# A change to a kernel

A Trainium2 kernel in raw Bass. Each change is traced through the code before it is run; then its result is given, and at the end why.

## The inputs

From the reference program:

~~~python
kernel_name = 'mk_perceiver_d1_seqx_r4_7f30c4'
~~~

The reference program's inputs, by name, type and shape:

~~~text
x: float32 [16, 64, 256]
ctx_1024: float32 [16, 1024, 256]
L0_xattn_cos: float32 [1024, 32]
L0_xattn_sin: float32 [1024, 32]
L0_xattn_ln_lat_g: float32 [256]
L0_xattn_ln_lat_b: float32 [256]
L0_xattn_ln_ctx_g: float32 [256]
L0_xattn_ln_ctx_b: float32 [256]
L0_xattn_Wq: float32 [256, 1024]
L0_xattn_Wkv: float32 [256, 2048]
L0_xattn_Wo: float32 [1024, 256]
L0_xattn_bo: float32 [256]
L0_attn_Wqkv: float32 [768, 256]
L0_attn_bqkv: float32 [768]
L0_attn_Wout: float32 [256, 256]
L0_attn_bout: float32 [256]
L0_attn_proj: float32 [16, 16, 64]
L0_ffn_Wg: float32 [256, 8]
L0_ffn_W1: float32 [8, 256, 1024]
L0_ffn_b1: float32 [8, 1024]
L0_ffn_W2: float32 [8, 1024, 256]
L0_ffn_b2: float32 [8, 256]
~~~

## The kernel

This version passes the check below. Parts that the changes do not touch are left out, as marked.

~~~python
from contextlib import ExitStack
import numpy as np
import concourse.bass as bass
from concourse import mybir
F32 = mybir.dt.float32
F32R = mybir.dt.float32r
U32 = mybir.dt.uint32
I32 = mybir.dt.int32
ALU = mybir.AluOpType
ACT = mybir.ActivationFunctionType
P = 128
B, N, D = 16, 64, 256
S = 1024
H, DH = 16, 64
HALF = DH // 2
INNER = H * DH
KC = D // P
PAIRS = H // 2
ST = S // P
TOK = B * N
TT = TOK // P
STEPS = B * PAIRS
TILES = B * ST
# ... lines 24 to 27 left out
F = 1024
FT = F // P
E = 8
# ... lines 31 to 33 left out
EARLY_TILES = 5
# ... lines 35 to 41 left out
def build(nc, x, ctx_1024, cos, sin, lat_g, lat_b, ctx_g, ctx_b, Wq, Wkv, Wo, bo, Wqkv, bqkv, Wout, bout, proj,
          Wg, W1, b1, W2, b2, out):
    with ExitStack() as ctx:
        def sem(name):
            return ctx.enter_context(nc.semaphore(name))
        def sb(name, shape, dt=F32, scope=ctx):
            return scope.enter_context(nc.sbuf_tensor(name, shape, dt))
        ident = sb("ident", [P, P])
        consts = sb("consts", [P, 8])
        vecs = sb("vecs", [P, 2, KC])
# ... lines 52 to 56 left out
        raw = sb("raw", [P, 2, ST, D])
# ... lines 58 to 61 left out
        vec_rows2 = sb("vec_rows2", [E * FT + 4, P])
        vecs2 = sb("vecs2", [P, E * FT + 4])
# ... lines 64 to 67 left out
        ones = sb("ones", [P, P])
        iota = sb("iota", [P, GT])
        before = sb("before", [P, TT + 1, E])
# ... lines 71 to 84 left out
        with ExitStack() as first:
# ... lines 86 to 96 left out
            latT = sb("latT", [P, KC, TOK], F32, first)
# ... lines 98 to 105 left out
        xl = raw[:, 1]
        qo = sb("qo", [P, PAIRS, TOK], F32, xattn)
        xattn.close()
        wqkv_raw = raw[:, 1, 0:6]
# ... lines 110 to 129 left out
        wo = sb("wo", [P, PAIRS, D], F32, lin)
# ... lines 131 to 169 left out
        bank = ctx.enter_context(nc.psum_tensor("bank", [P, 8, 512], F32))
        flat = bank[:].rearrange("p a b -> p (a b)")
        psK, psS = flat[:, 0:1024], flat[:, 1024:2048]
        psZ, psT, psZT, psO = bank[:, 4], bank[:, 5], bank[:, 6], (bank[:, 7, 0:N], bank[:, 6, D:D + N])
        heads = bank[:, 2:4].rearrange("p h (t n) -> p h t n", n=N)
        pr_by_head = pr[:].rearrange("p (t h n) -> p h t n", h=2, n=N)
# ... lines 176 to 192 stand in the diff
        b1_done = sem("b1_done")
        den_done, attT_ps, attT_done, w_ps, x1b_done, x2_done = (sem(n) for n in ("den_done", "attT_ps", "attT_done", "w_ps", "x1b_done", "x2_done"))
        xfT_ps, xfT_done, logit_ps, logit_done = (sem(n) for n in ("xfT_ps", "xfT_done", "logit_ps", "logit_done"))
        top_done, gap_done, gap_exp, gate_done = (sem(n) for n in ("top_done", "gap_done", "gap_exp", "gate_done"))
        second_done = sem("second_done")
        pick_done, row_done, upto_done = sem("pick_done"), sem("row_done"), sem("upto_done")
        xs_ps, xsT_done, h_ps, relu_done, e_ps, gb2_done, ys_done = (
            sem(n) for n in ("xs_ps", "xsT_done", "h_ps", "relu_done", "e_ps", "gb2_done", "ys_done"))
# ... lines 201 to 207 stand in the diff
        bn_done, stats_done, var_done, rstd_done, xhat_done = sem("bn_done"), sem("stats_done"), sem("var_done"), sem("rstd_done"), sem("xhat_done")
        xT_ps, ct_hi_done, ct_lo_done, x_hi_done, x_lo_done = sem("xT_ps"), sem("ct_hi_done"), sem("ct_lo_done"), sem("x_hi_done"), sem("x_lo_done")
        k_ps, kw_done, ku_done, kr_done = sem("k_ps"), sem("kw_done"), sem("ku_done"), sem("kr_done")
        sw_ld = [sem(f"sw_ld{i}") for i in range(2)]
        qs_done = sem("qs_done")
        s_ps, exp_done, clamp_done, p_hi_done, p_lo_done = sem("s_ps"), sem("exp_done"), sem("clamp_done"), sem("p_hi_done"), sem("p_lo_done")
        z_ps, rz_done, zn_done, zt_ps, zts_done, o_ps, o_half, o_done = (
            sem(n) for n in ("z_ps", "rz_done", "zn_done", "zt_ps", "zts_done", "o_ps", "o_half", "o_done"))
        y_ps, y_done, out_st, bo_ld, x2_ld, xbo_done = (sem(n) for n in ("y_ps", "y_done", "out_st", "bo_ld", "x2_ld", "xbo_done"))
# ... lines 217 to 219 left out
        def there(j):
            return 0 <= j < STEPS
        def expert_of(eng, g):
            return eng.value_load(group_expert[0:1, g:g + 1], min_val=0, max_val=E - 1)
        def place(j):
            return (j // PAIRS) % 2, j % PAIRS
        def hT(g, f):
# ... lines 227 to 234 stand in the diff
        @block.sync
        def _(sp):
            def ctx_rows(b):
# ... lines 238 to 240 left out
            for i in range(2):
                half = slice(i * TT // 2, (i + 1) * TT // 2)
                sp.dma_start(xl[:, half], x.rearrange("b n d -> (b n) d").rearrange("(t p) d -> p t d", p=P)[:, half]).then_inc(x_ld[i], 16)
# ... lines 244 to 247 left out
            sp.dma_start(raw[:, 0], ctx_rows(0)).then_inc(ctx_ld[0], 16)
# ... lines 249 to 252 left out
            sp.wait_ge(latT_ps, TT)
            sp.dma_start(raw[:, 1], ctx_rows(1)).then_inc(ctx_ld[1], 16)
            sp.wait_ge(fill_done, 2)
            sp.dma_start(x_slots[E * TOK:, :], fill[:]).then_inc(fill_st, 16)
            for r in range(KC):
                for h in range(2):
                    sp.dma_start(wout_raw[:, r, h * P:(h + 1) * P].rearrange("p (g d) -> p g d", d=AD),
                                 Wout[r * P:(r + 1) * P, :].rearrange("p (g h d) -> p h g d", h=2, d=AD)[:, h]).then_inc(wout_ld, 16)
            sp.dma_start(vec_rows2[0:E * FT, :], b1.rearrange("e (f p) -> (e f) p", p=P)).then_inc(vec2_ld, 16)
            sp.dma_start(vec_rows2[E * FT:, :], bqkv[0:2 * D].rearrange("(r p) -> r p", p=P)).then_inc(vec2_ld, 16)
            sp.dma_start(wg[:], Wg.rearrange("(k p) e -> p k e", p=P)).then_inc(misc_ld, 16)
            sp.wait_ge(feat_w_zero, 1)
            for h in range(AH):
                r = h % 8 * AD
                sp.dma_start(feat_w[r:r + AD, h // 8, h % 2 * AM:(h % 2 + 1) * AM], proj[h]).then_inc(proj_ld, 16)
            def step(j):
                if there(j + 2):
                    i = j % 2
                    wait(sp, kw_done, j + 3)
                    for r in range(4):
                        to, of = r * HALF, (r ^ 1) * HALF
                        sp.dma_start(ksw[to:to + HALF, i], kw[of:of + HALF, i]).then_inc(sw_ld[i], 16)
                if j >= 0 and there(j):
                    o = j % 2 * N
                    sp.dma_start(x_slots[j * N:(j + 1) * N, :], fill[o:o + N, :]).then_inc(fill_st, 16)
                if j % PAIRS == 1 and there(j + 15):
                    p, n = j // PAIRS % 2, j // PAIRS + 2
                    wait(sp, xT_ps, ST * (n - 1))
                    wait(sp, x_lo_done, ST * (n - 1))
                    sp.dma_start(raw[:, p], ctx_rows(n)).then_inc(ctx_ld[p], 16)
            for j in range(-2, 0):
# ... lines 284 to 303 stand in the diff
            def second_weights(e):
                sp.dma_start(w2_all[:, e:e + 2], W2[e:e + 2].rearrange("e (f p) d -> p e f d", p=P)).then_inc(w2_ld, 16)
            def accumulate_from(t):
                sp.wait_ge(x2_done, t + 1)
                sp.dma_start(acc[t * P:(t + 1) * P, :], raw[:, 0, t]).then_inc(acc_st, 16)
                if t == 0:
                    sp.dma_start(acc[TOK:, :], raw[:, 0, t]).then_inc(acc_st, 16)
# ... lines 311 to 315 left out
            sp.dma_start(b2_all[:], b2.partition_broadcast(P)).then_inc(b2_ld, 16)
# ... lines 317 to 326 left out
            sp.wait_ge(scattered, 16 * TOPK * EARLY_TILES)
# ... lines 328 to 332 left out
            sp.wait_ge(h_ps, FT // 2)
# ... lines 334 to 348 left out
        def _(pool):
# ... lines 350 to 377 left out
            def step(j):
                if there(j + 1):
                    i = (j + 1) % 2
                    wait(pool, ku_done, j + 2)
                    wait(pool, clamp_done, j + 1)
                    pool.wait_ge(sw_ld[i], ((j + 1) // 2 + 1) * 64)
                    pool.tensor_tensor(kr[:, i], kr[:, i], ksw[:, i], ALU.add).then_inc(kr_done, 1)
                if there(j + 7):
                    b, t = place(j + 7)
                    wait(pool, x_hi_done, j + 8)
                    pool.tensor_tensor(x_lo[:, b, t], raw[:, b, t], x_hi[:, b, t, 0:D].bitcast(F32), ALU.subtract).then_inc(x_lo_done, 1)
                if ST <= j + 12 and there(j + 12):
                    i = (j + 12) % 2
                    wait(pool, stats_done, j + 13)
                    pool.tensor_tensor(ve[:, i:i + 1], mv[:, i, 1:2], consts[:, 3:4], ALU.add).then_inc(var_done, 1)
                    wait(pool, var_done, j + 13)
                    pool.tensor_tensor(rstd[:, i:i + 1], ve[:, i:i + 1], consts[:, 2:3], ALU.pow).then_inc(rstd_done, 1)
# ... lines 395 to 446 left out
            def add_rows(g):
# ... lines 448 to 450 left out
                pool.indirect_dma_start(acc, bass.IndirectOffsetOnAxis(ap=result_no[:, g % 2:g % 2 + 1], axis=0), ys[:, g % 2], None,
                                        compute_op=ALU.add).then_inc(ys_st, 16)
# ... lines 453 to 458 left out
        def _(act):
            for f, tab in enumerate((ctab, stab)):
                act.wait_ge(tab_ps, f + 1)
                act.copy(tab[:], (psK, psS)[f]).then_inc(tab_done, 1)
            act.wait_ge(vec_ps, 1)
            act.copy(vecs[:].rearrange("p v k -> p (v k)"), psZ[:, 0:2 * KC]).then_inc(vec_done, 1)
            def lat_turned(t):
# ... lines 466 to 473 stand in the diff
                act.wait_ge(wk_ld, 16)
                act.copy(wk_hi[:, k], wk_raw[:, k]).then_inc(wk_hi_done, 1)
            def step(j):
                if there(j - 3):
                    wait(act, o_ps, j - 2)
                    wait(act, o_done, j - 3)
                    act.copy(o_part[:], psO[1]).then_inc(o_half, 1)
                if there(j):
                    wait(act, s_ps, j + 1)
                    wait(act, p_lo_done, j)
                    act.activation(pr_by_head, heads, ACT.Exp, scale=SCALE).then_inc(exp_done, 1)
                if there(j + 7):
                    b, t = place(j + 7)
                    if t == 0:
                        wait(act, z_ps, j + 7 - PAIRS)
                    wait(act, xhat_done, j + 8)
                    act.copy(x_hi[:, b, t, 0:D], raw[:, b, t]).then_inc(x_hi_done, 1)
                if there(j - 2):
                    i = j % 2
                    wait(act, rz_done, j - 1)
                    wait(act, zt_ps, j - 2)
                    act.activation(zn[:], psZ[:, 0:D], ACT.Identity, scale=rz[:, i:i + 1]).then_inc(zn_done, 1)
                if there(j):
                    i = j % 2
                    wait(act, clamp_done, j + 1)
                    wait(act, z_ps, j - 1)
                    act.copy(p_hi[:, i], pr[:]).then_inc(p_hi_done, 1)
                if there(j + 10):
                    b, t = place(j + 10)
                    wait(act, xT_ps, j + 11)
# ... lines 504 to 509 stand in the diff
                    act.copy(zts[:], psZT[:, 0:D]).then_inc(zts_done, 1)
            def queries(g, c):
                act.wait_ge(q_ps, PAIRS * c + g + 1)
# ... lines 513 to 528 stand in the diff
            queries(4, 1)
            step(-1)
            queries(6, 1)
            def weights_turned(n):
# ... lines 533 to 553 stand in the diff
                    last = act.activation(qkT[:, t % 2, r], bank[:, 7, r * P:(r + 1) * P], ACT.Identity, bias=vecs2[:, E * FT + r:E * FT + r + 1])
                last.then_inc(qk_done, 1)
            def features(t):
                act.wait_ge(f_ps, t + 1)
                for x_, to in enumerate((feat_q, feat_k)):
                    act.activation(to[:, t % 2], bank[:, 0:4, x_ * 2 * P:(x_ + 1) * 2 * P].rearrange("p r (b c) -> p r b c", b=2), ACT.Relu).then_inc(f_done, 1)
            def attention_turned(t):
# ... lines 561 to 563 left out
                act.copy(attT[:, t % 2].rearrange("p b c -> p (b c)"), bank[:, 5, 0:D]).then_inc(attT_done, 1)
            def input_turned(t):
                act.wait_ge(xfT_ps, t + 1)
                act.copy(xfT[:, t % 2], bank[:, 5, D:2 * D]).then_inc(xfT_done, 1)
# ... lines 568 to 570 left out
            def second_rows(t):
                act.wait_ge(xn_done[1], t + 1)
                act.copy(xn_all[:, 1, t, 0:D], xn_all[:, 0, t, 0:D]).then_inc(second_done, 1)
# ... lines 574 to 584 left out
            def bias_of(g):
                e = expert_of(act, g)
                act.copy(b1_now[:, g % 2], vecs2[:, bass.ds(e * FT, FT)]).then_inc(b1_done, 1)
# ... lines 588 to 610 left out
            act.wait_ge(relu_done, FT)
            bias_of(2)
            for g in range(2, GROUPS):
                if g + 1 < GROUPS:
                    if g == EARLY - 1:
                        act.wait_ge(group_done, 3)
                    act.wait_ge(relu_done, FT * g)
# ... lines 618 to 620 left out
        def _(dve):
# ... lines 622 to 626 left out
            for f in range(2):
                for r in range(4):
                    o = crep[:, f, :, r * HALF:(r + 1) * HALF]
                    last = dve.tensor_scalar(o, cs_raw[:, f], -1.0 if f == 1 and r % 2 == 1 else 1.0, None, ALU.mult)
            last.then_inc(crep_done, 1)
            for t in range(TT):
                if t % (TT // 2) == 0:
                    dve.wait_ge(x_ld[t // (TT // 2)], 16)
                dve.bn_stats(xl_st6[:, t], xl[:, t]).then_inc(xl_bn, 1)
                dve.wait_ge(xl_bn, t + 1)
                dve.bn_aggr(xl_mom[:, t], xl_st6[:, t]).then_inc(xl_stats, 1)
# ... lines 638 to 643 stand in the diff
                dve.tensor_tensor(wk_lo[:, k], wk_raw[:, k], wk_hi[:, k].bitcast(F32), ALU.subtract).then_inc(wk_lo_done, 1)
            def outputs(j):
                if there(j):
                    col = j // PAIRS * N
                    wait(dve, o_half, j + 1)
                    dve.tensor_tensor(qo[:, j % PAIRS, col:col + N], psO[0], o_part[:], ALU.add).then_inc(o_done, 1)
# ... lines 650 to 653 left out
            def step(j):
                if there(j + 11):
                    b, t = place(j + 11)
                    wait(dve, rstd_done, j + 12)
                    dve.scalar_tensor_tensor(out=raw[:, b, t], in0=raw[:, b, t], scalar=moments_of(j + 11)[0], in1=ctx_scale[:],
                                             op0=ALU.subtract, op1=ALU.mult).then_inc(scaled, 1)
                if j < STEPS:
                    outputs(j - 3)
                if there(j):
                    wait(dve, exp_done, j + 1)
                    dve.tensor_scalar(pr[:], pr[:], LOW, HIGH, ALU.max, ALU.min).then_inc(clamp_done, 1)
                if there(j + 11):
                    b, t = place(j + 11)
                    wait(dve, scaled, j + 12)
                    dve.scalar_tensor_tensor(out=raw[:, b, t], in0=raw[:, b, t], scalar=moments_of(j + 11)[1], in1=ctx_shift[:],
                                             op0=ALU.mult, op1=ALU.add).then_inc(xhat_done, 1)
                if ST <= j + 12 and there(j + 12):
# ... lines 671 to 673 left out
                    dve.bn_stats(bst[:, (j + 12) % 2], raw[:, b, t]).then_inc(bn_done, 1)
                if there(j + 2):
# ... lines 676 to 678 left out
                    dve.tensor_tensor(kw[:, i], psK, stab[:], ALU.mult).then_inc(kw_done, 1)
# ... lines 680 to 683 left out
                if there(j + 2):
                    i = j % 2
                    dve.tensor_tensor(kr[:, i], psK, ctab[:], ALU.mult).then_inc(ku_done, 1)
                if there(j + 10):
# ... lines 688 to 690 left out
                    dve.tensor_tensor(ct_lo[:, b, :, cols], psT[:, 0:D].rearrange("p (k c) -> p k c", k=KC),
                                      ct_hi[:, b, :, cols].bitcast(F32), ALU.subtract).then_inc(ct_lo_done, 1)
# ... lines 693 to 701 left out
                if j >= 0 and j % PAIRS == PAIRS - 2 and there(j + 2):
                    queries(j // PAIRS + 1)
            dve.wait_ge(ctx_ld[0], 16)
            for t in range(ST):
                dve.bn_stats(xl_st6[:, t], raw[:, 0, t]).then_inc(bn_done, 1)
                dve.wait_ge(bn_done, t + 1)
                dve.bn_aggr(xl_mom[:, t], xl_st6[:, t]).then_inc(stats_done, 1)
            dve.wait_ge(affine_ld, 32)
            step(-11)
# ... lines 711 to 722 stand in the diff
            step(-2)
            half_queries(3)
            step(-1)
            half_queries(5)
            half_queries(7)
            dve.wait_ge(q_act, PAIRS + 4)
            dve.wait_ge(q_dve, 4)
            def moments(c, t):
                dve.bn_stats(st6[:, c, t], raw[:, 0, t]).then_inc(l_bn[c], 1)
                dve.wait_ge(l_bn[c], t + 1)
                dve.bn_aggr(mom[:, c, t], st6[:, c, t]).then_inc(l_stats[c], 1)
            def normalise(c, t):
# ... lines 735 to 739 left out
                dve.tensor_scalar(to, raw[:, 0, t], mom[:, c, t, 0:1], rsd[:, c, t:t + 1], ALU.subtract, ALU.mult).then_inc(xn_done[c], 1)
            def projected(t):
                dve.wait_ge(y_ps, t + 1)
                dve.tensor_tensor(raw[:, 0, t], y_bank(t), raw[:, 0, t], ALU.add).then_inc(y_done, 1)
                dve.wait_ge(y_done, t + 1)
                moments(0, t)
            def values(t):
                if t == 0:
                    dve.wait_ge(misc_ld, 32)
# ... lines 749 to 755 left out
            def masked(t):
                dve.wait_ge(am_ps, t + 1)
                for h in range(2):
                    dve.tensor_tensor(am[:, t % 2, h], bank[:, h].rearrange("p (g c) -> p g c", g=APAIRS),
                                      mask[:].unsqueeze(1).to_broadcast([P, APAIRS, N]), ALU.mult).then_inc(am_done, 1)
# ... lines 761 to 778 left out
            def gating(t):
# ... lines 780 to 792 left out
                dve.tensor_tensor(picked[:, t], pick[:, 0, t], pick[:, 1, t], ALU.add).then_inc(chosen, 1)
# ... lines 794 to 796 left out
                dve.tensor_tensor(before[:, t + 1], before[:, t], picked[:, t], ALU.add).then_inc(prefix_done, 1)
            def gates(t):
                dve.wait_ge(gap_exp, t + 1)
                dve.tensor_scalar(gate[:, 0, t:t + 1], gate[:, 1, t:t + 1], 1.0, None, ALU.add).then_inc(gate_done, 1)
# ... lines 801 to 803 left out
                dve.tensor_tensor(xn_all[:, 1, t, D + 1:D + 2], gate[:, 1, t:t + 1], xn_all[:, 0, t, D + 1:D + 2], ALU.mult).then_inc(row_done, 1)
            def slots(t):
                gates(t)
                dve.wait_ge(rank_ps, t + 1)
                dve.tensor_tensor(of_slot[:, t], bank[:, 7, 0:E], slot_0[:], ALU.add).then_inc(slot_step, 1)
                dve.wait_ge(slot_step, 3 * t + 1)
                dve.tensor_tensor(slot_of[:, t], pick[:, :, t], of_slot[:, t].unsqueeze(1).to_broadcast([P, TOPK, E]), ALU.mult).then_inc(slot_step, 1)
                dve.wait_ge(slot_step, 3 * t + 2)
                dve.tensor_reduce(slot_f[:, :, t], slot_of[:, t], mybir.AxisListType.X, ALU.add).then_inc(slot_step, 1)
                dve.wait_ge(slot_step, 3 * t + 3)
                dve.tensor_copy(slot[:, :, t], slot_f[:, :, t]).then_inc(slot_done, 1)
            def constants():
                dve.wait_ge(o_ps, STEPS)
# ... lines 817 to 823 left out
                dve.tensor_scalar(slot_0[:], iota[:, 0:E], float(TOK), -1.0, ALU.mult, ALU.add)
                dve.tensor_scalar(group_steps[:], iota[:, 0:TOK // ROWS], float(ROWS), None, ALU.mult)
                dve.tensor_scalar(group_full[:], iota[:, 0:TOK // ROWS], float(ROWS), float(ROWS), ALU.mult, ALU.add)
                for k in range(TOPK):
                    dve.scalar_tensor_tensor(out=xn_all[:, k, :, D], in0=iota[:, 0:TT], scalar=float(P), in1=numbers[:].to_broadcast([P, TT]),
# ... lines 829 to 846 stand in the diff
                k = TOK // ROWS
                ranks = iota[:, 0:n].unsqueeze(2).to_broadcast([P, n, E])
# ... lines 849 to 851 left out
                dve.tensor_reduce(n_exp[:, 0], n_over[:], mybir.AxisListType.X, ALU.add).then_inc(count_done, 1)
                dve.wait_ge(count_done, done + 2)
                if early is not None:
                    dve.tensor_tensor(n_exp[:, 0], n_exp[:, 0], early, ALU.add).then_inc(count_done, 1)
                    done += 1
                    dve.wait_ge(count_done, done + 2)
                dve.tensor_tensor(n_upto[:], n_exp[:, 0].unsqueeze(1).to_broadcast([P, E, E]), upto[:], ALU.mult).then_inc(count_done, 1)
                dve.wait_ge(count_done, done + 3)
                dve.tensor_reduce(n_exp[:, 1], n_upto[:], mybir.AxisListType.X, ALU.add).then_inc(count_done, 1)
# ... lines 861 to 864 left out
                dve.tensor_reduce(group_f[:, 0:n], group_cmp[:, 0:n], mybir.AxisListType.X, ALU.add).then_inc(count_done, 1)
                dve.wait_ge(count_done, done + 7)
                dve.tensor_scalar(group_expert[:, first:first + n], group_f[:, 0:n], float(E - 1), None, ALU.min).then_inc(group_done, 1)
            def group_rows(first, n, done, early=None):
# ... lines 869 to 872 left out
                if early is not None:
                    dve.tensor_tensor(n_exp[:, 2], n_exp[:, 2], early, ALU.add).then_inc(count_done, 1)
                    done += 1
                    dve.wait_ge(count_done, done + 2)
                dve.scalar_tensor_tensor(out=n_exp[:, 3], in0=n_exp[:, 2], scalar=-float(ROWS), in1=slot_0[:], op0=ALU.mult, op1=ALU.add).then_inc(count_done, 1)
                dve.tensor_scalar(group_r[:, 0:n], iota[:, 0:n], float(ROWS), 1.0 - E * TOK, ALU.mult, ALU.add).then_inc(count_done, 1)
                dve.wait_ge(count_done, done + 4)
                dve.tensor_tensor(group_v[:, 0:n], group_r[:, 0:n].unsqueeze(2).to_broadcast([P, n, E]),
                                  n_exp[:, 3].unsqueeze(1).to_broadcast([P, n, E]), ALU.add).then_inc(count_done, 1)
                dve.wait_ge(count_done, done + 5)
                dve.tensor_tensor(group_v[:, 0:n], group_v[:, 0:n], group_in[:, 0:n], ALU.mult).then_inc(count_done, 1)
                dve.wait_ge(count_done, done + 6)
                dve.tensor_reduce(group_r[:, 0:n], group_v[:, 0:n], mybir.AxisListType.X, ALU.add).then_inc(count_done, 1)
# ... lines 886 to 892 stand in the diff
                dve.tensor_scalar(n_exp[:, 4], n_exp[:, 1], float(EARLY), None, ALU.min).then_inc(count_done, 1)
                dve.wait_ge(count_done, 15)
                dve.scalar_tensor_tensor(out=n_exp[:, 5], in0=n_exp[:, 2], scalar=float(EARLY), in1=n_exp[:, 4], op0=ALU.min, op1=ALU.subtract).then_inc(count_done, 1)
            for s in range(TT):
# ... lines 897 to 899 left out
                if s == EARLY_TILES + 2:
# ... lines 901 to 916 left out
            def rows_turned(g):
                dve.wait_ge(xs_ps, g + 1)
                dve.tensor_copy(xsT[:, g % 2], bank[:, 2, 0:D].rearrange("p (k c) -> p k c", k=KC)).then_inc(xsT_done, 1)
# ... lines 920 to 923 left out
            def second_bias(g):
                if g == 0:
                    dve.wait_ge(b2_ld, 16)
                e = expert_of(dve, g)
                dve.tensor_scalar(gb2[:, g % 2], b2_all[:, bass.ds(e, 1)].rearrange("p o d -> p (o d)"), xs[:, g % XB, D + 1:D + 2], None, ALU.mult).then_inc(gb2_done, 1)
            def weighted_rows(g):
                dve.wait_ge(gb2_done, g + 1)
                dve.wait_ge(e_ps, g + 1)
                dve.scalar_tensor_tensor(out=ys[:, g % 2], in0=bank[:, 4, 0:D], scalar=xs[:, g % XB, D + 1:D + 2], in1=gb2[:, g % 2],
                                         op0=ALU.mult, op1=ALU.add).then_inc(ys_done, 1)
# ... lines 934 to 943 left out
            gating(TT - 1)
            second_bias(1)
# ... lines 946 to 952 stand in the diff
            second_bias(2)
            numbers_of(2)
# ... lines 955 to 963 left out
        def _(pe):
            pe.wait_ge(ident_done, 2)
            pe.wait_ge(crep_done, 1)
            for f in range(2):
                for t in range(ST):
                    last = pe.transpose((psK, psS)[f][:, t * P:(t + 1) * P], crep[:, f, t], ident[:])
                last.then_inc(tab_ps, 1)
            pe.wait_ge(vec_ld, 32)
# ... lines 972 to 981 stand in the diff
                    b, g = place(j)
                    wait(pe, kr_done, j + 1)
                    wait(pe, exp_done, j)
                    if g == 0:
                        pe.wait_ge(qs_done, j // PAIRS + 1)
                    for t in range(ST):
                        for c in range(2):
                            at = t * P + c * N
                            for h in range(2):
# ... lines 991 to 996 stand in the diff
                    wait(pe, ku_done, j + 2)
                    if g == 0:
                        wait(pe, ct_lo_done, j + 2 + PAIRS)
                    for c in range(2):
                        cols = slice(c * 512, (c + 1) * 512)
# ... lines 1002 to 1005 left out
                if there(j + 10):
                    b, t = place(j + 10)
                    wait(pe, xhat_done, j + 11)
                    wait(pe, ct_lo_done, j + 10)
# ... lines 1010 to 1015 stand in the diff
                    wait(pe, o_done, j - 2)
                    for k in range(KC):
                        last = pe.transpose(psZT[:, k * P:(k + 1) * P], zn[:, k * P:(k + 1) * P], ident[:])
# ... lines 1019 to 1022 left out
                if there(j - 1):
# ... lines 1024 to 1027 left out
                    if g == 0:
                        wait(pe, x_lo_done, j - 1 + PAIRS)
# ... lines 1030 to 1035 left out
                if there(j - 2):
# ... lines 1037 to 1039 left out
                    for k in range(KC):
                        for r in range(2):
                            rows = slice(r * DH, (r + 1) * DH)
                            for h in range(2):
                                last = pe.matmul(psO[r][h * DH:(h + 1) * DH], wv[rows, k, g * P + h * DH:g * P + (h + 1) * DH],
                                                 zts[rows, k * P + h * N:k * P + (h + 1) * N], start=(k == 0), stop=(k == KC - 1))
                    last.then_inc(o_ps, 1)
            def queries(g, c):
# ... lines 1048 to 1053 stand in the diff
                    pe.wait_ge(q_act, g - 3)
                if c == 1:
                    before_act, before_dve = ((7, 0), (8, 0), (8, 0), (9, 0), (9, 1), (10, 1), (10, 2), (11, 2))[g]
# ... lines 1057 to 1059 left out
                for k in range(KC):
                    last = pe.matmul(q_bank(g, c), wq_raw[:, k, g * P:(g + 1) * P], latT[:, k, c * 512:(c + 1) * 512], start=(k == 0), stop=(k == KC - 1))
                last.then_inc(q_ps, 1)
            for t in range(TT // 2):
                turn_lat(t)
            pe.wait_ge(vec_done, 1)
            for g in range(PAIRS):
# ... lines 1067 to 1078 stand in the diff
            pe.wait_ge(consts_done, 1)
            step(-2)
            queries(3, 1)
            queries(4, 1)
            step(-1)
# ... lines 1084 to 1086 left out
            pe.wait_ge(q_act, PAIRS + 4)
            pe.wait_ge(q_dve, 4)
            def weights_turned(n):
# ... lines 1090 to 1107 stand in the diff
                    last = pe.matmul(y_bank(t), qo[:, g, t * P:(t + 1) * P], wo[:, g], start=(g == 0), stop=(g == PAIRS - 1))
                if end == PAIRS:
                    last.then_inc(y_ps, 1)
            def turn(t):
                pe.wait_ge(xn_done[0], t + 1)
                if t == 0:
                    pe.wait_ge(lw_done, 8)
                for k in range(KC):
                    last = pe.transpose(bank[:, 5, k * P:(k + 1) * P], xn[:, t % 2, k * P:(k + 1) * P], ident[:])
# ... lines 1117 to 1132 stand in the diff
                pe.wait_ge(xnT_done, t + 1)
                if t == 0:
                    pe.wait_ge(o_done, STEPS)
                if t >= 3:
                    pe.wait_ge(slot_step, 3 * (t - 3) + 1)
                for r in range(4):
                    for k in range(KC):
                        last = pe.matmul(bank[:, 7, r * P:(r + 1) * P], wqkvT[:, k, r * P:(r + 1) * P], xnT[:, t % 2, k], start=(k == 0), stop=(k == KC - 1))
                last.then_inc(qk_ps, 1)
            def values(t):
# ... lines 1143 to 1145 left out
                    pe.wait_ge(x2_done, t - 1)
                for k in range(KC):
                    last = pe.matmul(bank[:, 6, 0:D], xnT[:, t % 2, k], wqkvT[:, k, 2 * D:3 * D], start=(k == 0), stop=(k == KC - 1))
# ... lines 1149 to 1155 stand in the diff
                    pe.wait_ge(att_done, t)
                pe.wait_ge(qk_done, t + 1)
                for x_ in range(4):
                    for r in range(4):
                        rows = slice(r * HALF, (r + 1) * HALF)
                        last = pe.matmul(bank[:, r, x_ * P:(x_ + 1) * P], feat_w[rows, x_ % 2], qkT[rows, t % 2, x_], start=True, stop=True)
                last.then_inc(f_ps, 1)
            def products(t):
                pe.wait_ge(f_done, 2 * (t + 1))
                for g in range(APAIRS):
                    for b in range(2):
                        for h in range(2):
                            rows, cols = slice(h * AM, (h + 1) * AM), slice(b * N, (b + 1) * N)
                            last = pe.matmul(bank[cols, h, g * N:(g + 1) * N], feat_k[rows, t % 2, g % 4, g // 4, cols], feat_q[rows, t % 2, g % 4, g // 4, cols],
                                             start=True, stop=True)
                last.then_inc(am_ps, 1)
# ... lines 1172 to 1199 left out
            def logits(t):
# ... lines 1201 to 1203 left out
                if t:
                    pe.wait_ge(slot_step, 3 * (t - 1) + 1)
# ... lines 1206 to 1208 left out
            def rank(t):
# ... lines 1210 to 1213 left out
                pe.matmul(bank[:, 7, 0:E], ones[:], before[:, t], start=False, stop=True, skip_group_check=True).then_inc(rank_ps, 1)
            for s in range(TT):
# ... lines 1216 to 1221 left out
                if s + 2 < TT:
                    project_heads(s + 2, 0, 4)
                if 0 <= s - 2:
                    logits(s - 2)
# ... lines 1226 to 1240 stand in the diff
                    turn(s + 1)
                weighted(s)
            def rows_turned(g):
# ... lines 1244 to 1246 left out
                for k in range(KC):
                    last = pe.transpose(bank[:, 2, k * P:(k + 1) * P], xs[:, g % XB, k * P:(k + 1) * P], ident[:])
                last.then_inc(xs_ps, 1)
            def hidden(g, first, end):
# ... lines 1251 to 1253 left out
                for f in range(first, end):
                    if f % 2 == 0 and g * FT + f >= 6:
                        pe.wait_ge(relu_done, g * FT + f - 4)
# ... lines 1257 to 1260 left out
            def rows_out(g):
# ... lines 1262 to 1267 left out
                for f in range(FT):
                    pe.wait_ge(relu_done, FT * g + f + 1)
# ... lines 1270 to 1277 left out
            hidden(0, 0, FT // 2)
            project(TT - 1)
            rank(TT - 2)
            hidden(0, FT // 2, FT)
            rows_turned(1)
            rows_out(0)
            turn_input(TT - 1)
            hidden(1, 0, FT // 2)
            logits(TT - 1)
# ... lines 1287 to 1293 stand in the diff
            rows_out(2)
            pe.wait_ge(group_done, 4)
            rows_turned(3)
            for g in range(EARLY, GROUPS):
                hidden(g, 0, FT)
# ... lines 1299 to 1323 left out
~~~

## The check

Each version is built for the chip and then run in the instruction-level simulator with its race detector on. The run must end, and the outputs must be finite and agree with the reference within bounds. A version can fail by a data race, a semaphore race, a deadlock, NaN or inf, wrong values, a read of memory that it has not written, or a refusal by the build. The simulator fills memory that was never written with NaN and refuses most reads of bytes that still belong to an earlier tile.

## Change 1, to the kernel above

~~~diff
--- before.py
+++ after.py
@@ -176,17 +176,18 @@
         wq_ld, wk_ld, wv_ld, wo_ld, cs_ld, vec_ld, affine_ld = (sem(n) for n in ("wq_ld", "wk_ld", "wv_ld", "wo_ld", "cs_ld", "vec_ld", "affine_ld"))
         x_ld = [sem(f"x_ld{i}") for i in range(2)]
         ctx_ld = [sem(f"ctx_ld{i}") for i in range(2)]
-        vec2_ld, wout_ld, wqkv_ld, misc_ld, b2_ld, proj_ld = (sem(n) for n in ("vec2_ld", "wout_ld", "wqkv_ld", "misc_ld", "b2_ld", "proj_ld"))
+        vec2_ld, wout_ld, misc_ld, b2_ld, proj_ld = (sem(n) for n in ("vec2_ld", "wout_ld", "misc_ld", "b2_ld", "proj_ld"))
+        wqkv_ld = [sem(f"wqkv_ld{i}") for i in range(2)]
         w1_ld = [sem(f"w1_ld{i}") for i in range(WB)]
         xs_ld = [sem(f"xs_ld{i}") for i in range(XB)]
         w2_ld, acc_st, ys_st = sem("w2_ld"), sem("acc_st"), sem("ys_st")
         fill_done, fill_st, scattered, prefix_done, rank_ps, count_done, slot_done, group_done, chosen = (
             sem(n) for n in ("fill_done", "fill_st", "scattered", "prefix_done", "rank_ps", "count_done", "slot_done", "group_done", "chosen"))
-        slot_step, early_ps, total_ps = sem("slot_step"), sem("early_ps"), sem("total_ps")
+        slot_step, count_ps = sem("slot_step"), sem("count_ps")
         no_done = sem("no_done")
         lin_consts, feat_w_zero, mask_done = sem("lin_consts"), sem("feat_w_zero"), sem("mask_done")
         vbd_zero, vbd_ones = sem("vbd_zero"), sem("vbd_ones")
-        lw_ps, lw_done, vec2_ps, vec2_done = sem("lw_ps"), sem("lw_done"), sem("vec2_ps"), sem("vec2_done")
+        lw_ps, lw_done = sem("lw_ps"), sem("lw_done")
         l_bn, l_stats, l_var, l_rstd, xn_done = ([sem(f"{n}{c}") for c in range(2)] for n in ("l_bn", "l_stats", "l_var", "l_rstd", "xn_done"))
         xnT_ps, xnT_done, v_ps, v_done, qk_ps, qk_done = (sem(n) for n in ("xnT_ps", "xnT_done", "v_ps", "v_done", "qk_ps", "qk_done"))
         f_ps, f_done, am_ps, am_done, c_ps, rec_done, att_done = (sem(n) for n in ("f_ps", "f_done", "am_ps", "am_done", "c_ps", "rec_done", "att_done"))
@@ -201,7 +202,7 @@
         vec_ps, vec_done = sem("vec_ps"), sem("vec_done")
         ident_done, consts_done = sem("ident_done"), sem("consts_done")
         xl_bn, xl_stats, xl_var, xl_rstd, xl_norm = sem("xl_bn"), sem("xl_stats"), sem("xl_var"), sem("xl_rstd"), sem("xl_norm")
-        latT_ps, latT_done = sem("latT_ps"), sem("latT_done")
+        latT_ps, latT_done, latT_dve = sem("latT_ps"), sem("latT_done"), sem("latT_dve")
         wk_hi_done, wk_lo_done, scaled = sem("wk_hi_done"), sem("wk_lo_done"), sem("scaled")
         crep_done, tab_ps, tab_done = sem("crep_done"), sem("tab_ps"), sem("tab_done")
         q_ps, q_act, q_dve = sem("q_ps"), sem("q_act"), sem("q_dve")
@@ -227,8 +228,10 @@
             return raw[:, 1, g % 2 * 4 + f // 2, f % 2 * ROWS:(f % 2 + 1) * ROWS]
         def h_bank(g, f):
             return bank[:, (0, 1, 3)[(g * FT // 2 + f // 2) % 3], f % 2 * ROWS:(f % 2 + 1) * ROWS]
+        def lat_bank(t):
+            return bank[:, (7, 6, 0, 1, 7, 6, 7, 6)[t]]
         def y_bank(t):
-            return bank[:, (2, 3)[t] if t < 2 else 4, 0:D]
+            return bank[:, t if t < 2 else 4, 0:D]
         def q_bank(g, c):
             return bank[:, (2, 3, 4)[g % 3] if c else g % 4, :]
         block = ctx.enter_context(nc.Block())
@@ -284,20 +287,24 @@
                 step(j)
             for j in range(STEPS):
                 step(j)
-                if j == STEPS - 14:
+                if j in (STEPS - 14, STEPS - 13):
+                    half = slice((j - STEPS + 14) * TT // 2, (j - STEPS + 15) * TT // 2)
                     sp.wait_ge(x_lo_done, TILES - ST)
                     sp.wait_ge(xT_ps, TILES - ST)
-                    sp.dma_start(raw[:, 0], x.rearrange("b n d -> (b n) d").rearrange("(t p) d -> p t d", p=P)).then_inc(x2_ld, 16)
-                if j == STEPS - 10:
+                    sp.dma_start(raw[:, 0, half], x.rearrange("b n d -> (b n) d").rearrange("(t p) d -> p t d", p=P)[:, half]).then_inc(x2_ld, 16)
+                if j in (STEPS - 10, STEPS - 9):
+                    half = slice((j - STEPS + 10) * PAIRS // 2, (j - STEPS + 11) * PAIRS // 2)
                     sp.wait_ge(k_ps, STEPS - PAIRS)
-                    sp.dma_start(wo[:], Wo.rearrange("(g p) n -> p g n", p=P)).then_inc(wo_ld, 16)
-                if j == STEPS - 7:
+                    sp.dma_start(wo[:, half], Wo.rearrange("(g p) n -> p g n", p=P)[:, half]).then_inc(wo_ld, 16)
+                if j in (STEPS - 7, STEPS - 6):
+                    i = j - STEPS + 7
                     sp.wait_ge(x_lo_done, TILES)
                     sp.wait_ge(xT_ps, TILES)
+                    sp.dma_start(wqkv_raw[:, 3 * i:3 * i + 3], Wqkv.rearrange("(r p) c -> p r c", p=P)[:, 3 * i:3 * i + 3]).then_inc(wqkv_ld[i], 16)
+                if j == STEPS - 5:
                     sp.wait_ge(s_ps, STEPS - PAIRS)
                     sp.dma_start(bo_all[:], bo.partition_broadcast(P)).then_inc(bo_ld, 16)
                     sp.dma_start(bout_all[:], bout.partition_broadcast(P)).then_inc(bo_ld, 16)
-                    sp.dma_start(wqkv_raw, Wqkv.rearrange("(r p) c -> p r c", p=P)).then_inc(wqkv_ld, 16)
             sp.wait_ge(ku_done, STEPS)
             sp.dma_start(v_bias[:], bqkv[2 * D:3 * D].partition_broadcast(P)).then_inc(misc_ld, 16)
             sp.wait_ge(o_ps, STEPS)
@@ -466,8 +473,8 @@
                 if t == 0:
                     act.wait_ge(vec_done, 1)
                 act.wait_ge(latT_ps, t + 1)
-                for k in range(KC):
-                    last = act.activation(latT[:, k, t * P:(t + 1) * P], bank[:, 6 + t % 2, k * P:(k + 1) * P], ACT.Identity,
+                for k in range(1 if t < TT // 2 else KC):
+                    last = act.activation(latT[:, k, t * P:(t + 1) * P], lat_bank(t)[:, k * P:(k + 1) * P], ACT.Identity,
                                           bias=vecs[:, 1, k:k + 1], scale=vecs[:, 0, k:k + 1])
                 last.then_inc(latT_done, 1)
             def key_weights(k):
@@ -504,6 +511,8 @@
                     if t == 0:
                         wait(act, k_ps, j + 10 - PAIRS)
                     act.copy(ct_hi[:, b, :, t * P:(t + 1) * P], psT[:, 0:D].rearrange("p (k c) -> p k c", k=KC)).then_inc(ct_hi_done, 1)
+                if j >= STEPS - 10:
+                    late_turns(j)
                 if there(j - 2):
                     wait(act, zt_ps, j - 1)
                     wait(act, o_ps, j - 2)
@@ -513,16 +522,15 @@
                 act.copy(qo[:, g, c * 512:(c + 1) * 512], q_bank(g, c)).then_inc(q_act, 1)
             for t in range(TT // 2):
                 lat_turned(t)
+            key_weights(0)
+            key_weights(1)
             for g in range(PAIRS):
                 queries(g, 0)
                 if g < TT // 2:
                     lat_turned(TT // 2 + g)
-                if g in (5, 6):
-                    key_weights(g - 5)
-                if g >= 2:
-                    step(g - 12)
+                if g >= 1:
+                    step(g - 11)
             queries(0, 1)
-            step(-4)
             step(-3)
             queries(2, 1)
             step(-2)
@@ -533,21 +541,22 @@
                 act.wait_ge(lw_ps, n + 1)
                 w, c = (woutT, n) if n < 2 else (wqkvT, n - 2)
                 act.copy(w[:, :, c * P:(c + 1) * P], psT[:, 0:D].rearrange("p (k c) -> p k c", k=KC)).then_inc(lw_done, 1)
+            def late_turns(j):
+                if j == STEPS - 10:
+                    act.wait_ge(vec_ps, 2)
+                    act.copy(vecs2[:], psT[:, 0:E * FT + 4]).then_inc(vec_done, 1)
+                if j in (STEPS - 9, STEPS - 8):
+                    weights_turned(j - STEPS + 9)
+                if STEPS - 5 <= j <= STEPS:
+                    weights_turned(j - STEPS + 7)
             def turned(t):
                 act.wait_ge(xnT_ps, t + 1)
                 act.copy(xnT[:, t % 2].rearrange("p k c -> p (k c)"), bank[:, 5, 0:D]).then_inc(xnT_done, 1)
             for j in range(STEPS + 3):
                 step(j)
-                if j == STEPS - 10:
-                    act.wait_ge(vec2_ps, 1)
-                    act.copy(vecs2[:], psT[:, 0:E * FT + 4]).then_inc(vec2_done, 1)
-                if j in (STEPS - 9, STEPS - 8):
-                    weights_turned(j - STEPS + 9)
-                if STEPS - 5 <= j <= STEPS:
-                    weights_turned(j - STEPS + 7)
                 if j == STEPS + 1:
                     turned(0)
-            act.wait_ge(vec2_done, 1)
+            act.wait_ge(vec_done, 2)
             def keys_queries(t):
                 act.wait_ge(qk_ps, t + 1)
                 for r in range(4):
@@ -638,6 +647,11 @@
             for t in range(TT):
                 dve.wait_ge(xl_rstd, t // (TT // 2) + 1)
                 dve.tensor_scalar(xl[:, t], xl[:, t], xl_mom[:, t, 0:1], xl_rsd[:, t:t + 1], ALU.subtract, ALU.mult).then_inc(xl_norm, 1)
+                if t == TT // 2 - 1:
+                    dve.wait_ge(vec_done, 1)
+                    for u in range(TT // 2):
+                        dve.wait_ge(latT_ps, u + 1)
+                        dve.tensor_scalar(latT[:, 1, u * P:(u + 1) * P], lat_bank(u)[:, P:2 * P], vecs[:, 0, 1:2], vecs[:, 1, 1:2], ALU.mult, ALU.add).then_inc(latT_dve, 1)
             def key_weights(k):
                 dve.wait_ge(wk_ld, 16)
                 dve.wait_ge(wk_hi_done, k + 1)
@@ -711,12 +725,11 @@
             def half_queries(g):
                 dve.wait_ge(q_ps, PAIRS + g + 1)
                 dve.tensor_copy(qo[:, g, 512:1024], q_bank(g, 1)).then_inc(q_dve, 1)
-            for j in range(-10, -3):
+            key_weights(0)
+            key_weights(1)
+            for j in range(-10, -2):
                 step(j)
-                if j in (-6, -5):
-                    key_weights(j + 6)
             half_queries(1)
-            step(-3)
             dve.wait_ge(q_act, PAIRS)
             queries(0)
             dve.wait_ge(tab_done, 2)
@@ -829,18 +842,18 @@
                                              op0=ALU.mult, op1=ALU.add)
             for j in range(STEPS):
                 step(j)
-                if STEPS - 5 <= j <= STEPS - 2:
+                if STEPS - 4 <= j <= STEPS - 1:
                     dve.wait_ge(bo_ld, 32)
-                    dve.wait_ge(x2_ld, 16)
-                    for t in range(2 * (j - STEPS + 5), 2 * (j - STEPS + 6)):
+                    dve.wait_ge(x2_ld, 32)
+                    for t in range(2 * (j - STEPS + 4), 2 * (j - STEPS + 5)):
                         dve.tensor_tensor(raw[:, 0, t], raw[:, 0, t], bo_all[:], ALU.add).then_inc(xbo_done, 1)
             dve.wait_ge(xbo_done, TT)
+            projected(0)
+            projected(1)
             outputs(STEPS - 3)
-            projected(0)
             normalise(0, 0)
             step(STEPS)
             outputs(STEPS - 2)
-            projected(1)
             outputs(STEPS - 1)
             constants()
             def group_experts(rows_of, thresholds, op, first, n, done, early=None):
@@ -886,7 +899,7 @@
                 dve.wait_ge(count_done, done + 7)
                 dve.tensor_scalar(group_at[:, first:first + n], group_r[:, 0:n], float(E * TOK), None, ALU.add).then_inc(group_done, 1)
             def early_counts():
-                dve.wait_ge(early_ps, 1)
+                dve.wait_ge(count_ps, 1)
                 group_experts(bank[:, 4, 0:E], group_full, ALU.is_ge, 0, EARLY, 0)
             def early_rows():
                 group_rows(0, EARLY, 7)
@@ -946,7 +959,7 @@
             numbers_of(1)
             rows_turned(2)
             slots(TT - 1)
-            dve.wait_ge(total_ps, 1)
+            dve.wait_ge(count_ps, 2)
             group_experts(bank[:, 7, E:2 * E], group_steps, ALU.is_gt, EARLY, LATE, 16, n_exp[:, 5])
             group_rows(EARLY, LATE, 24, n_exp[:, 5])
             weighted_rows(1)
@@ -972,10 +985,13 @@
             pe.transpose(psZ[:, 0:2 * KC], vec_rows[:], ident[0:2 * KC, 0:2 * KC]).then_inc(vec_ps, 1)
             def turn_lat(t):
                 pe.wait_ge(xl_norm, t + 1)
-                if t >= 2:
-                    pe.wait_ge(latT_done, t - 1)
+                if t == 2:
+                    pe.wait_ge(tab_done, 1)
+                if t >= TT // 2:
+                    pe.wait_ge(latT_done, (1, 2, 5, 6)[t - TT // 2])
+                    pe.wait_ge(latT_dve, min(t - 3, 2))
                 for k in range(KC):
-                    last = pe.transpose(bank[:, 6 + t % 2, k * P:(k + 1) * P], xl[:, t, k * P:(k + 1) * P], ident[:])
+                    last = pe.transpose(lat_bank(t)[:, k * P:(k + 1) * P], xl[:, t, k * P:(k + 1) * P], ident[:])
                 last.then_inc(latT_ps, 1)
             def step(j):
                 if there(j):
@@ -991,6 +1007,8 @@
                                 rows = slice(h * DH, (h + 1) * DH)
                                 last = pe.matmul(heads[c * N:(c + 1) * N, h, t], kr[rows, j % 2, at:at + N], qs[rows, b, g], start=True, stop=True)
                     last.then_inc(s_ps, 1)
+                if j in (STEPS - 2, STEPS - 1):
+                    project_heads(j - STEPS + 2, 0, PAIRS)
                 if there(j + 2):
                     b, g = place(j + 2)
                     w = slice(g * P, (g + 1) * P)
@@ -1010,6 +1028,8 @@
                     for k in range(KC):
                         last = pe.transpose(psT[:, k * P:(k + 1) * P], raw[:, b, t, k * P:(k + 1) * P], ident[:])
                     last.then_inc(xT_ps, 1)
+                if j >= STEPS - 10:
+                    late_turns(j)
                 if there(j - 2):
                     wait(pe, zn_done, j - 1)
                     wait(pe, zts_done, j - 2)
@@ -1048,6 +1068,7 @@
                 if g == 0:
                     pe.wait_ge(latT_done, (c + 1) * TT // 2)
                     if c == 0:
+                        pe.wait_ge(latT_dve, TT // 2)
                         pe.wait_ge(tab_done, 2)
                         pe.wait_ge(wq_ld, 16)
                 if c == 0 and g >= 4:
@@ -1067,12 +1088,11 @@
                 queries(g, 0)
                 if g < TT // 2:
                     turn_lat(TT // 2 + g)
-                if g >= 2:
-                    step(g - 12)
+                if g >= 1:
+                    step(g - 11)
             queries(0, 1)
-            step(-4)
+            step(-3)
             queries(1, 1)
-            step(-3)
             queries(2, 1)
             pe.wait_ge(q_act, 6)
             pe.wait_ge(wk_lo_done, 2)
@@ -1090,18 +1110,27 @@
                 if n:
                     pe.wait_ge(lw_done, n)
                 if n == 0:
-                    pe.wait_ge(vec2_done, 1)
+                    pe.wait_ge(vec_done, 2)
                     pe.wait_ge(wout_ld, 64)
-                if n == 2:
-                    pe.wait_ge(wqkv_ld, 16)
+                if n in (2, 5):
+                    pe.wait_ge(wqkv_ld[n // 5], 16)
                 for k in range(KC):
                     w, c = (wout_raw, n) if n < 2 else (wqkv_raw, n - 2)
                     last = pe.transpose(psT[:, k * P:(k + 1) * P], w[:, c, k * P:(k + 1) * P], ident[:])
                 last.then_inc(lw_ps, 1)
+            def late_turns(j):
+                if j == STEPS - 10:
+                    pe.wait_ge(ct_lo_done, TILES)
+                    pe.wait_ge(vec2_ld, 32)
+                    pe.transpose(psT[:, 0:E * FT + 4], vec_rows2[:], ident[0:E * FT + 4, 0:E * FT + 4]).then_inc(vec_ps, 1)
+                if j in (STEPS - 9, STEPS - 8):
+                    weights_turned(j - STEPS + 9)
+                if STEPS - 5 <= j <= STEPS:
+                    weights_turned(j - STEPS + 7)
             def project_heads(t, first, end):
                 if first == 0 and t == 0:
-                    pe.wait_ge(exp_done, STEPS)
-                    pe.wait_ge(wo_ld, 16)
+                    pe.wait_ge(ku_done, STEPS)
+                    pe.wait_ge(wo_ld, 32)
                 if first == 0 and t >= 3:
                     pe.wait_ge(y_done, t)
                 for g in range(first, end):
@@ -1117,16 +1146,6 @@
                 last.then_inc(xnT_ps, 1)
             for j in range(STEPS + 3):
                 step(j)
-                if j == STEPS - 10:
-                    pe.wait_ge(ct_lo_done, TILES)
-                    pe.wait_ge(vec2_ld, 32)
-                    pe.transpose(psT[:, 0:E * FT + 4], vec_rows2[:], ident[0:E * FT + 4, 0:E * FT + 4]).then_inc(vec2_ps, 1)
-                if j in (STEPS - 9, STEPS - 8):
-                    weights_turned(j - STEPS + 9)
-                if STEPS - 5 <= j <= STEPS:
-                    weights_turned(j - STEPS + 7)
-                if j in (STEPS - 1, STEPS):
-                    project_heads(j - STEPS + 1, 0, PAIRS)
                 if j == STEPS:
                     turn(0)
             def keys_queries(t):
@@ -1149,7 +1168,8 @@
                 last.then_inc(v_ps, 1)
             def features(t):
                 if t == 0:
-                    pe.wait_ge(vec2_done, 1)
+                    pe.wait_ge(vec_done, 2)
+                    pe.wait_ge(exp_done, STEPS)
                     pe.wait_ge(y_done, 2)
                     pe.wait_ge(proj_ld, 16 * AH)
                 else:
@@ -1226,15 +1246,15 @@
                 features(s)
                 if 0 <= s - 1:
                     project(s - 1)
+                if s + 2 < TT:
+                    project_heads(s + 2, 4, 6)
+                products(s)
                 if 0 <= s - 2:
                     rank(s - 2)
                 if s == EARLY_TILES + 1:
                     pe.wait_ge(y_done, TT)
                     pe.wait_ge(prefix_done, EARLY_TILES)
-                    pe.matmul(bank[:, 4, 0:E], ones[:], before[:, EARLY_TILES], start=True, stop=True).then_inc(early_ps, 1)
-                if s + 2 < TT:
-                    project_heads(s + 2, 4, 6)
-                products(s)
+                    pe.matmul(bank[:, 4, 0:E], ones[:], before[:, EARLY_TILES], start=True, stop=True).then_inc(count_ps, 1)
                 if s + 2 < TT:
                     project_heads(s + 2, 6, PAIRS)
                 if s + 1 < TT:
@@ -1287,7 +1307,7 @@
             hidden(1, FT // 2, FT)
             rows_turned(2)
             pe.wait_ge(prefix_done, TT)
-            pe.matmul(bank[:, 7, E:2 * E], ones[:], before[:, TT], start=True, stop=True).then_inc(total_ps, 1)
+            pe.matmul(bank[:, 7, E:2 * E], ones[:], before[:, TT], start=True, stop=True).then_inc(count_ps, 1)
             rank(TT - 1)
             rows_out(1)
             hidden(2, 0, FT)
~~~

### Trace

1. The diff in order.
   - Semaphores: `wqkv_ld` becomes a list of two. `early_ps`/`total_ps` become `count_ps`. `vec2_ps`/`vec2_done` fold into `vec_ps`/`vec_done`. `latT_dve` is new.
   - `lat_bank(t)` is banks 7,6,0,1,7,6,7,6. `y_bank` for t=0,1 moves from banks 2,3 to 0,1.
   - Sync: `x2_ld`, `wo_ld` and `wqkv_ld` loads are halved, and the `bo_all`/`bout_all` loads move to j=STEPS-5.
   - Activation: k=1 of the first four latent tiles is dropped, `key_weights` comes earlier, steps run one slot earlier, and `late_turns` goes inside `step`.
   - Vector: writes `latT[:, 1]` for u=0..3, `key_weights` is earlier, step(-3) precedes `half_queries(1)`, xbo is one step later, and `projected(1)` comes before `outputs(STEPS-3)`.
   - Tensor: `turn_lat` waits, `project_heads` at STEPS-2 and STEPS-1 inside `step`, `late_turns` inside `step`, `exp_done` moved to `features`, `products` before `rank`.

2. Split loads. TT=8, so at j=114,115 `half` is 0:4, then 4:8. The only printed consumer waits `x2_ld, 32`, the full sum, so an intermediate mixture of 16s is never trusted. `wo` slices are also 0:4 and 4:8, with `wo_ld, 32`. `wqkv_raw` rows 0:3 signal semaphore 0 and rows 3:6 signal semaphore 1. The turns n=2..4 read c=0..2 and n=5..7 read c=3..5; `if n in (2, 5)` waits index 0 and then 1. Both loads follow `x_lo_done, TILES` and `xT_ps, TILES`, so raw[:,1] is free.

3. Can the later `bo` load starve Vector? Sync at j=123 waits `kw_done` 126, which Vector gives in step(123). Vector asks for `bo_ld` only after step(124). `s_ps` 120 is long past. Closed.

4. Merged semaphores. `vec_ps` is raised twice, both times by Tensor; `vec_done` twice, both by Activation in queue order. A wait for 1 means vecs and a wait for 2 means vecs2. `count_ps` is raised twice by Tensor, early before total, and Vector waits 1 then 2. No other engine's increment can fill either count.

5. Latent turns. Tiles 0,1 go to banks 7,6. Tile 2 goes to bank 0, which held the psK table: `if t == 2: pe.wait_ge(tab_done, 1)` covers the Activation copy of psK, banks 0 and 1, so tile 3 is covered too. Tile 4 reuses bank 7: `latT_done` 1 and `latT_dve` 1. Tile 5 reuses bank 6: 2 and 2. Tile 6 follows tile 4: `latT_done` 5. Tile 7 follows tile 5: 6. Tiles 4..7 are read by Activation alone. `queries(0,0)` writes bank 0 after `latT_done` 4, `latT_dve` 4 and `tab_done` 2, which also covers bank 1 and both halves of latT columns 0:512.

6. Does Vector block itself? At t=3 it has raised `xl_norm` to 4 before waiting for `vec_done` 1 and `latT_ps` 1..4. Tensor needs `tab_done` 1, whose chain starts at `crep_done`, raised earlier by Vector. Activation's vec copy needs only `vec_ps`. No cycle. `vecs[:, 0, 1:2]` and `vecs[:, 1, 1:2]` are two fp32 pointer scalars of one dtype, and there is one PSUM tensor input: legal. Activation computed scale times input plus bias, as mult/add does.

7. Same-bank readers. For u=0..3, Activation reads columns 0:128 and Vector reads 128:256 of one bank, both gated only by `latT_ps, u+1`. Nothing orders these two reads. The Trainium skill's PSUM page states that Activation and Vector reads of one bank and quadrant at the same moment collide on silicon, disjoint columns included. The bytes are disjoint and neither access writes, so this is no ordinary data race; whether the check's bank-conflict test counts two reads is not shown by the code. This stays an open risk.

8. Early steps. For g=1..7 Tensor and Activation run step(-10)..step(-4). At g=1 Tensor issues queries(1,0), turn_lat(5), step(-10), and Activation consumes in the same order. xhat 1 comes from Vector step(-11). Tensor step(-9) needs `ct_lo_done` 1 from Vector step(-10), which needs Activation step(-10). Vector's `key_weights` needs `wk_hi_done`, raised by Activation before queries. The `wk_ld` issue line is left out.
   Step(-3) follows queries(0,1), which needs q_act 7 and no q_dve, so Vector running it before `half_queries(1)` is safe. Tensor step(-2) writes banks 0,1 after q_act 6, meaning queries(4,0) and (5,0) are read.

9. `late_turns` is a closure used before its definition, but only for j>=118, after both definitions have run. At j=118 Tensor waits `ct_lo_done` 128, raised in Vector step(117). Both engines place the late turn after the ct turn and before the zt part, so Activation's `vec_ps` 2 needs nothing behind it. n=0 waits `vec_done` 2 and later n wait `lw_done` n, guarding psT. `turn(0)` waits `lw_done` 8.

10. Projection into banks 0,1. Step(126) waits `ku_done` 128, the last read of psK, raised in Vector step(125); kw precedes ku on Vector. No K product follows at j=126 or 127. qo tokens 0:256 belong to batches 0..3, finished long before. `features(0)` waits `y_done` 2 for banks 0,1 and `exp_done` STEPS for banks 2,3.

11. Vector tail. `projected(1)` needs `y_ps` 2, issued in Tensor step(127) after scores and before that step's `o_done` 125 wait. That count comes from `outputs(124)` inside Vector step(127) anyway. Tensor step(128) needs `o_done` 126, from `outputs(125)` right after the projections. `normalise(0,0)` precedes step(128), so `turn(0)` is fed. No cycle.

12. Reordered attention. `products(s)` waits only `f_done` from Activation and writes banks 0,1; `rank` writes bank 7 and the accumulating y group sits in bank 4. At s=6 the early count into bank 4 still waits `y_done` 8, and s+2=8 means no y group is open. `slot_step` waits of later keys and logits still follow `rank(s-2)`. The middle of `rank` and the Vector loop are left out, but the move takes the waits of `rank` and of the early count from in front of `products` and puts the `f_done` wait of `products` in front of them.

13. Weighing: no missing wait, bad count or cycle was found. The riskiest new access is the paired Activation/Vector read of one latent bank. Its reuse by writers is closed by `pe.wait_ge(latT_dve, min(t - 3, 2))` and `pe.wait_ge(latT_dve, TT // 2)`; its read-against-read overlap is unordered and would be a B if counted. The forecast is a pass, with that reservation.

Verdict before the run: it passes the check (chance of passing: 70 in 100).

### Result

The version failed with a data race.

~~~text
PsumBankConflict: PSUM bank conflict (core 0): Activation READ(bank) and the earlier DVE READ(bank) both use PSUM bank 7, partitions 0-31, and nothing orders them: the earlier instruction is DVE instruction #33 and engine Activation is only synchronized with DVE instructions through #29.
Prior Instruction I-6663 : DVE TensorScalarPtr wait:S[latT_ps]>=1 out=[dt.float32@latT_set+1024:[[2048, 128], [1, 128]]] in=[dt.float32@bank_set+3712:[[4096, 128], [1, 128]], dt.float32@vecs_set+1:[[4, 128], [1, 1]], dt.float32@vecs_set+3:[[4, 128], [1, 1]]] op0=AluOpType.mult reverse0=False op1=AluOpType.add reverse1=False apply_transpose=False is_tensor_scalar_addr=False is_scalar_tensor_tensor=False is_tensor_tensor_scan=False negate_second_output=False  update:S[latT_dve]++1
Current Instruction I-3230 : ACT Activation wait:S[latT_ps]>=1 out=[dt.float32@latT_set:[[2048, 128], [1, 128]]] in=[dt.float32@bank_set+3584:[[4096, 128], [1, 128]], dt.float32@vecs_set+2:[[4, 128], [1, 1]], dt.float32@vecs_set:[[4, 128], [1, 1]], 0] func=ActivationFunctionType.Identity  update:S[latT_done]++1
~~~

## Trying a fix

Step 7 left this open: for u = 0, `latT_ps` 1 alone releases both Activation I-3230 and Vector I-6663 onto bank 7, so their reads are unordered. Tiles 1 to 3 share the slip. Vector must wait for Activation's `latT_done` of the same tile.

~~~diff
--- before.py
+++ after.py
@@ -651,5 +651,5 @@
                     dve.wait_ge(vec_done, 1)
                     for u in range(TT // 2):
-                        dve.wait_ge(latT_ps, u + 1)
+                        dve.wait_ge(latT_done, u + 1)
                         dve.tensor_scalar(latT[:, 1, u * P:(u + 1) * P], lat_bank(u)[:, P:2 * P], vecs[:, 0, 1:2], vecs[:, 1, 1:2], ALU.mult, ALU.add).then_inc(latT_dve, 1)
             def key_weights(k):
~~~

`latT_done` u + 1 follows Activation's read of tile u and, through its own wait, Tensor's `latT_ps` u + 1. All four shared banks are covered, and the later reuse still waits `latT_dve`. Activation's first four turns need nothing that Vector does after this wait, so no cycle arises. The remaining risk is a second fault that this early stop hid in the long rescheduled tail. Chance of passing: 82 in 100.

The patched version passed the check.

The pass confirms that Vector's wait for `latT_done` u + 1 orders the two readers in all four shared banks, and that no hidden second fault fails the check; the patched version was not run on a chip. It cures the fault. The rule asks only that the two reads of a tile be ordered, in either direction; the patch lets Vector wait. It gives up the overlap of Activation's and Vector's reads of one tile, though Vector may still read tile u while Activation reads tile u + 1. The split of the work stays.

## Why change 1 failed

The message and the Trainium skill's PSUM page give the rule: two engines may not use one PSUM bank in the same 32-partition quadrant at once, reads included. Before the change Activation alone read both halves of each latent tile, so its queue kept the reads apart.

A chip would be exposed too: the page gives status 1004 and mostly wrong data for overlapping Activation and Vector reads, disjoint columns included. How often these two short reads overlap was not measured.

The trace in hindsight. Step 7 had the exact pair and then let it go: "whether the check's bank-conflict test counts two reads is not shown by the code". The check does not say whether it counts such reads, but the PSUM page that the step cited includes them. An order known to be missing should have weighed toward a failure before the run.

Step 13 is false where it says "no missing wait, bad count or cycle was found", since step 7 had just found a missing order. Step 5 checked Tensor's reuse of the banks; its counts hold, and the patched version keeps those waits, but they say nothing about the two readers.

To carry over. When any two of Tensor, Activation and Vector use PSUM, check that their accesses fall in different banks (or quadrants) or are ordered, even when two engines only read disjoint columns. A shared producer semaphore orders neither reader against the other.
